# A change to a kernel

A Trainium2 kernel in raw Bass. Each change is traced through the code before it is run; then its result is given, and at the end why.

## The inputs

From the reference program:

~~~python
kernel_name = 'mk_gnn_resnorm_d1_gnn_r32_c59dbb'
_drawn_inputs = setup_inputs
def setup_inputs(seed: int=0):
    np.random.seed(seed)
    _w = jnp.asarray
    def _rec_inputs():
        import jax
        import jax.numpy as jnp
        _gk = jax.random.key(seed)
        x = -0.0003713 + 1 * jax.random.normal(jax.random.fold_in(_gk, 1), (3125, 256), jnp.float32)
        src = jax.random.randint(jax.random.fold_in(_gk, 2), (50000,), 0, 3125, jnp.int32)
        dst = jax.random.randint(jax.random.fold_in(_gk, 3), (50000,), 0, 3125, jnp.int32)
        _o = jnp.argsort(dst, stable=True)
        src = src[_o]
        dst = dst[_o]
        edge_type_8 = jax.random.randint(jax.random.fold_in(_gk, 12), (50000,), 0, 8, jnp.int32)
        return (x, src, dst, edge_type_8)
    x, src, dst, edge_type_8 = _rec_inputs()
    def _L0_gnn_setup():
        import jax, jax.numpy as jnp
        import numpy as np
        N, E = (50000, 25000)
        IN = HID = OUT = 256
        K = 3
        def _gcn_norm(edge_index, num_nodes):
            row, col = (edge_index[0], edge_index[1])
            deg = jax.ops.segment_sum(jnp.ones((edge_index.shape[1],), jnp.float32), col, num_segments=num_nodes)
            dis = jnp.where(deg > 0, jax.lax.rsqrt(jnp.maximum(deg, 1.0)), 0.0)
            return dis[row] * dis[col]
        def _tagconv(x, src, dst, norm, W, b):
            out = x @ W[0]
            h = x
            for k in range(1, K + 1):
                msg = norm[:, None] * h[src]
                h = jax.ops.segment_sum(msg, dst, num_segments=x.shape[0])
                out = out + h @ W[k]
            return out + b
        key = jax.random.key(seed)
        ks = jax.random.split(key, 9)
        s = 0.02
        return {'x': jax.random.normal(ks[0], (N, IN), dtype=jnp.float32), 'edge_index': jax.random.randint(ks[1], (2, E), 0, N, dtype=jnp.int32), 'edge_type': jax.random.randint(ks[2], (E,), 0, 8, dtype=jnp.int32), 'W1': jax.random.normal(ks[3], (K + 1, IN, HID), dtype=jnp.float32) * s, 'b1': jnp.zeros((HID,), dtype=jnp.float32), 'W2': jax.random.normal(ks[4], (K + 1, HID, HID), dtype=jnp.float32) * s, 'b2': jnp.zeros((HID,), dtype=jnp.float32), 'W3': jax.random.normal(ks[5], (K + 1, HID, OUT), dtype=jnp.float32) * s, 'b3': jnp.zeros((OUT,), dtype=jnp.float32)}
    _L0_gnn_all = _L0_gnn_setup()
    _L0_gnn_in = {k: v for k, v in _L0_gnn_all.items() if k in ('W1', 'b1', 'W2', 'b2', 'W3', 'b3')}
    del _L0_gnn_all
    return {'x': x, 'src': src, 'dst': dst, 'edge_type_8': edge_type_8, 'L0_gnn_W1': _L0_gnn_in['W1'], 'L0_gnn_b1': _L0_gnn_in['b1'], 'L0_gnn_W2': _L0_gnn_in['W2'], 'L0_gnn_b2': _L0_gnn_in['b2'], 'L0_gnn_W3': _L0_gnn_in['W3'], 'L0_gnn_b3': _L0_gnn_in['b3']}
def setup_inputs(seed=0):
    import zlib
    import numpy as np
    out = dict(_drawn_inputs(seed))
    spreads = {'L0_gnn_b1': (0.0, 0.544), 'L0_gnn_b2': (0.0, 0.1), 'L0_gnn_b3': (0.0, 0.1)}
    factors = {'L0_gnn_W1': 3.608}
    for name, (base, spread) in spreads.items():
        noise = np.random.default_rng([zlib.crc32(name.encode()), seed]).standard_normal(out[name].shape)
        drawn = base * np.exp(spread * noise) if base else spread * noise
        out[name] = jnp.asarray(drawn.astype(out[name].dtype))
    for name, factor in factors.items():
        out[name] = (out[name] * factor).astype(out[name].dtype)
    return out
~~~

## The kernel

This version passes the check below. Parts that the changes do not touch are left out, as marked.

~~~python
from contextlib import ExitStack
import concourse.bass as bass
from concourse import mybir
P = 128
N = 3125
E = 50000
F = 256
NT = 25
NP = NT * P
TAIL = N - (NT - 1) * P
WIN = 128
GRAN = 16
GD = 5
GS = 4
GW = GS * GD
TD = 19
ND = TD * P
DENSE = [*range(TD), NT - 1]
TAILAT = (NT - 1) * P
BH = GS * -(-ND // GW)
BT = TAILAT // GD
NTB = -(-N // GD) - BT
NW = BH + NTB
NG = -(-NW // GS)
NC = BH * GD
TC = TAILAT - BT * GD
NQ = 3
QW = 5
QK = -(-BH // P)
HALF = 64
GH = 32
GV = 5
PG = 2
PW = PG * GV
PF = PW - 1
NPAIR = -(-(N - ND) // (PG * GH))
NE = NPAIR * PW
NR = NE + NTB
NHOP = 2 * (NT - 1 - TD)
NGA = NHOP * PF
NST = GV * (NT - 1 - TD)
WG = WIN // GRAN
FULL = (GV - 1) * WG
NSLOT, NFIRST = 24, 16
SGW = 18
FIRST = {3: 2, 5: 5, 7: 7, 9: 10, 11: 12, 13: 15, 15: 17, 17: 20, 18: 22, 19: 25}
STEPS = {4: 5, 8: 10, 11: 15, 15: 20, 19: 25}
JZ = 1536
HP = 125
HN = N // HP
HV = HN + 1
KQ = 2
QB = 2 * QW + 1
MID = (GD - 1) / 2
VALID = MID * MID + 0.5
KEYS = NT * GD
BV = 8
NB = -(-NW // BV)
NO = 3
CST = 22
RULED = 25
OUTSIDE = 4096.0
LATER = (0, 2, 5, 9, 10, 15)
AHEAD = 4
EARLY = {("T", 0, 1): (2, 3), ("P", 0, 3, 1): (4, 5), ("P", 0, 3, 2): (6,)}
MARKS = {("T", 0, 1): 5, ("P", 0, 3, 0): 7, ("P", 0, 3, 2): 9}
AQ = (0, 1)
VL = 2
RB = 4
SC = 64.0
SV = 16.0
EPS = 1e-5
XC = (0, 3, 6, 9, 13, 17, 21, 24, 25)
NCH = -(-E // P)
PT = 9
LOW = 2.0 ** -5
HIGH = 60000.0
AMAX = 87.5
NAM = 4 * NT
ALU = mybir.AluOpType
ACT = mybir.ActivationFunctionType
AX = mybir.AxisListType
F32 = mybir.dt.float32
F16 = mybir.dt.float16
# ... lines 85 to 87 left out
def rows(t):
    return P if t < NT - 1 else TAIL
def schedule():
    out = [("T", 0, 0), ("T", 0, 1)]
    for t in range(NT):
        if t + 2 < NT:
            out.append(("T", 0, t + 2))
        out.append(("P", 0, 3, t))
    for L in range(3):
        for k in (2, 1, 0):
            done, at, turned, fresh = [], 0, 0, []
            steps = FIRST if (L, k) == (0, 2) else STEPS
            for i, t in enumerate(DENSE):
                out.append(("P", L, k, t))
                if k == 0 and L < 2:
                    out += [("P", L + 1, 3, c) for c in fresh]
                    fresh = done[turned:]
                    out += [("T", L + 1, c) for c in fresh]
                    turned = len(done)
                done.append(t)
                for s in range(at, steps.get(i, at)):
                    out.append(("G", L, k, s))
                    if last_step(s):
                        out.append(("P", L, k, tile_of(s)))
                        done.append(tile_of(s))
                        assert s == steps[i] - 1
                at = steps.get(i, at)
        if L < 2:
            out += [("P", L + 1, 3, c) for c in fresh]
            out += [(*what, c) for what in (("T", L + 1), ("P", L + 1, 3)) for c in done[turned:]]
    return out
def tile_of(s):
    return TD + s // GV
def last_step(s):
    return s % GV == GV - 1
def window(g, v):
    return g * GV + (v if g % PG == 0 else (v + 1) % GV)
def fetches(s):
    v, g = s % GV, P // GH * (s // GV)
    d = PF * (g // PG) + P // GH * v
    if v < GV - 1:
        return [(d + j, window(g + j, v)) for j in range(P // GH)]
    return [(d + j, window(g + PG * j, v)) for j in range(P // (GH * PG))]
def multiplied(s):
    v, g = s % GV, P // GH * (s // GV)
    share = PG if last_step(s) else 1
    d = PF * (g // PG) + P // GH * v
    return [(d + j // share, window(g + j, v)) for j in range(P // GH)]
def ring():
    slots, use, before = list(range(NFIRST)), {}, {}
    out = []
    for n in range(9 * NGA):
        if n == NGA:
            slots = list(range(NFIRST, NSLOT)) + slots
        b = slots.pop(0)
        slots.append(b)
        use[b] = use.get(b, 0) + 1
        out.append((b, use[b], before.get(b)))
        before[b] = n
    return out
def general_path(nc, x, edges, Ws, bb, vd, out, A8, bank, cst, dg, w, g, lnb, identf, onesf, S, s_msg):
    line = []
    region = A8[:, :, :].rearrange("p a b -> p (a b)")
    at = [0]
    def take(n, dt=F32):
        v = region[:, at[0]:at[0] + 4 * n].bitcast(dt)
        at[0] += 4 * n
        return v
# ... lines 156 to 168 left out
    def op(name, fn, inc=1):
        line.append((name, fn, inc))
    def loop(fns, lp):
        line.append(("loop", fns, lp))
    def opened(e):
        e.sem_inc(S["s_ld"], 1)
        e.sem_inc(S["s_turn"], 1)
# ... lines 176 to 186 left out
    DG = bank[7]
    op("pe", lambda e: e.matmul(DG[:, 0:NT], oh[:, 0:P], oh[:, 0:NT], start=True, stop=False, skip_group_check=True))
    loops = [0]
    def deg_dve(e, i, n0):
        e.wait_ge(S["s_ld"], i + n0 + 1)
        e.tensor_scalar(oh[:, 0:P], iot[:, 0:P], dlo[:, bass.ds(i, 1)], None, ALU.is_equal)
        e.tensor_scalar(oh[:, P:P + NT], iot[:, 0:NT], dhi[:, bass.ds(i, 1)], None,
                        ALU.is_equal).then_inc(S["s_lp"], 1)
    def deg_pe(e, i, n0):
        e.wait_ge(S["s_lp"], i + n0 + 1)
        e.matmul(DG[:, 0:NT], oh[:, 0:P], oh[:, P:P + NT], start=False, stop=False,
                 skip_group_check=True).then_inc(S["s_ld"], 1)
# ... lines 199 to 212 left out
    def turned(t):
        for c in range(2):
            op("pe", lambda e, c=c: e.transpose(bank[6][:, c * P:(c + 1) * P], gt[:, c * P:(c + 1) * P],
                                                identf[:, :]))
        op("dve", lambda e: e.tensor_copy(gTs[:, :, t * P:(t + 1) * P],
                                          bank[6][:, 0:F].rearrange("p (c m) -> p c m", c=2)))
    def project(L, k, t, acc, first):
        for c in range(2):
            op("pe", lambda e, c=c: e.matmul(acc, gTs[:, c, t * P:(t + 1) * P], Wf[:, c, k, :],
                                             start=(first and c == 0), stop=False, skip_group_check=True))
    def v_out(t, acc, b):
        op("dve", lambda e: e.tensor_scalar(wt, acc, cst[:, 0, t:t + 1], None, ALU.mult))
        op("sp", lambda e: e.dma_start(vd[b][t * P:(t + 1) * P, :], wt), 16)
# ... lines 226 to 230 left out
    for L in range(3):
# ... lines 232 to 246 left out
                def hop_dve(e, i, n0, q=q):
                    e.wait_ge(S["s_ld"], i + n0 + 1)
                    e.tensor_copy(smi[:, 0:1], srcI[:, bass.ds(i, 1)])
                    e.tensor_scalar(sm[:, 0:1], dstF[:, bass.ds(i, 1)], float(-q * PT * P), None,
                                    ALU.add).then_inc(S["s_lp"], 1)
                    e.wait_ge(S["s_lp"], 2 * i + n0 + n0 - NCH + 1)
                    e.tensor_scalar(oh, iot, sm[:, 0:1], None, ALU.is_equal).then_inc(S["s_lp"], 1)
                def hop_pool(e, i, n0, ms=s_msg[loops[0] - 1], src=vd[(k + 1) % 2 if k < 2 else 1]):
                    e.wait_ge(S["s_lp"], 2 * i + n0 + n0 - NCH + 1)
                    e.sem_inc(S["s_pl"], 1)
                    e.indirect_dma_start(msg, None, src[:, :],
                                         bass.IndirectOffsetOnAxis(ap=smi[:, 0:1], axis=0)).then_inc(ms, 16)
                def hop_pe(e, i, n0, ms=s_msg[loops[0] - 1], tiles=tiles, accs=accs):
                    e.wait_ge(S["s_lp"], 2 * i + n0 + n0 - NCH + 2)
                    e.wait_ge(ms, i * 16 + 16)
                    for n, t in enumerate(tiles):
                        mm = e.matmul(accs[t], oh[:, n * P:(n + 1) * P], msg, start=False, stop=False,
                                      skip_group_check=True)
                    mm.then_inc(S["s_ld"], 1)
# ... lines 266 to 318 left out
def low_half(acc, t):
    return (acc[:, F:512], P) if t < NT - 1 else (acc[HALF:P, 0:F], HALF)
def members(n):
    return (n,) if n < NT - 4 else (NT - 4, NT - 3) if n < NT - 2 else (NT - 2, NT - 1)
def turn(n):
    return min(n, NT - 4) + (n >= NT - 2)
def spot(n):
    return n % RB if n < NT - 4 else RB + n - (NT - 4) if n < NT - 2 else n - (NT - 2)
def groups_of(i):
    last = [-1] + [(P * (j + 1) - 1) // GW for j in range(TD)] + [NG - 1]
    return list(range(last[i] + 1, last[i + 1] + 1)) if i < len(DENSE) else []
def trailing(sched, empty, split):
    out = []
    held = None
    waiting = []
    def ends():
        return [("V",) + it[1:] for it in waiting]
    for it in sched:
# ... lines 337 to 341 left out
        L, k, t = it[1:]
# ... lines 343 to 345 left out
        if (L, k) == (0, 2):
            if t in DENSE:
                gs = [("B", gi) for gi in groups_of(DENSE.index(t) + 1)]
                out += gs[:empty] + waiting + gs[empty:split] + ends() + gs[split:] + [("A", DENSE.index(t))]
                waiting = []
            waiting.append(it)
# ... lines 352 to 359 left out
        if held and (L, k) != (0, 3):
            out.append(held)
            held = None
    return out
def bass_tag_gnn_layernorm(nc, x, table, heads, edges, Ws, bs, vd, vh, degd, out):
    SCHED = schedule()
    pe_no, v_no, t_no = {}, {}, {}
    n_of, free_of = {}, {}
    steps = 0
    for it in SCHED:
        if it[0] == "T":
            t_no[it[1:]] = len(t_no)
        elif it[0] == "G":
            if not last_step(it[3]):
                steps += 1
                free_of[it[1:]] = ("s_gm", steps)
        else:
            pe_no[it[1:]] = len(pe_no)
# ... lines 378 to 382 left out
    RING = ring()
    HOPS = [(L, k) for L in range(3) for k in (2, 1, 0)]
    for L, k in HOPS:
# ... lines 386 to 388 left out
    order = {(L, k): sorted(range(NT), key=lambda t: pe_no[(L, k, t)]) for L in range(3) for k in range(4)}
    vbuf = {(L, k): (L + 3 - k) % 2 for L in range(3) for k in (3, 2, 1)}
    with ExitStack() as ctx:
        def sb(name, shape, dt):
            return ctx.enter_context(nc.sbuf_tensor(name, shape, dt))
        def ps(name, shape, dt):
            return ctx.enter_context(nc.psum_tensor(name, shape, dt))
        def sem(name):
            return ctx.enter_context(nc.semaphore(name))
        A8 = sb("A8", [P, NT, NC], F8)
        AT = sb("AT", [P, NT, TC + HALF], F16)
        V = [sb(f"V{i}", [P, NT, 512], F16) for i in range(2)]
        SG = sb("SG", [P, NE, GH], F8)
        KS = sb("KS", [P, NR], I32)
        KD = sb("KD", [P, NR], F16)
# ... lines 404 to 407 left out
        GB = sb("GB", [P, NSLOT, 512], F16)
        gT = sb("gT", [P, NT, 2, 2, P], F16)
# ... lines 410 to 437 left out
        XT = [*(v1[:, 8192 + 512 * i:8704 + 512 * i].bitcast(F32) for i in range(9)),
              *(v1[:, 512 * i:512 * i + 512].bitcast(F32) for i in range(16))]
        g2 = GB[:, NFIRST:NSLOT, :].rearrange("p a b -> p (a b)")
        OB = w1[:, 0:NO * P * BV].rearrange("p (r u j v) -> p r u j v", r=NO, u=BV // VL, v=VL)
        iotaB = w1[:, 3072:3072 + P * VL].rearrange("p (j v) -> p j v", v=VL)
        KKb = w1[:, 3328:3328 + QK * P]
        OK = g2[:, 0:NO * KEYS * BV].rearrange("p (r u j v) -> p r u j v", r=NO, u=BV // VL, v=VL)
# ... lines 445 to 449 left out
        OH = v0[0:HP, 6400:6400 + HV * HALF].rearrange("p (u j v) -> p u j v", u=U2, v=VL)
        OQ = v0[0:HP, 8192:8192 + HV * QB].rearrange("p (u j v) -> p u j v", u=U2, v=VL)
        OG = v0[0:HP, 8704:8704 + HV * 4 * NPAIR].rearrange("p (u j v) -> p u j v", u=U2, v=VL)
# ... lines 453 to 459 left out
        G = g1[:, 8960:8960 + 4 * P * (QW + 1)].bitcast(I32).rearrange("p (q s e) -> p q s e", q=QW + 1, s=2)
# ... lines 461 to 466 left out
        for e, (L, k, t) in p_of.items():
# ... lines 468 to 479 left out
        PB = [bank[bank_of[e]] for e in range(len(p_of))]
        TB = bank[3:5]
        CB = bank[3]
        BB = bank[5:7]
        names = ("s_h s_w s_b s_cst s_cnt s_idx s_wk s_ki s_kt s_kb s_ka s_hs s_oh s_up s_og s_gc s_vis s_ev "
                 "s_ob s_dw s_dr s_dt s_wq s_wi s_deg s_dg s_sq s_cs s_whi s_wp s_ps s_a1 s_d1 s_a2 "
                 "s_v s_gx s_g s_tp s_th s_tl s_z s_ln s_sd s_o s_dd s_st s_ck s_pk s_flag s_turn s_lp "
                 "s_ld s_pl s_at s_at0 s_sg s_dl s_pc s_ps5 s_cp5 s_k5 s_t5 s_s5 s_gm s_nr s_wl").split()
        S = {n: sem(n) for n in names}
        t2 = w[:, 2:4, :]
        s_xl = [sem(f"s_xl{i}") for i in range(RB)]
        s_x = [sem(f"s_x{i}") for i in range(len(XC) - 1)]
        s_ol = [sem(f"s_ol{i}") for i in range(RB)]
        s_msg = [sem(f"s_msg{i}") for i in range(9 * NQ)]
        s_gl = [sem(f"s_gl{i}") for i in range(QW + 1)]
        s_vd = [sem(f"s_vd{i}") for i in range(2)]
        s_gb = [sem(f"s_gb{i}") for i in range(NSLOT)]
        block = ctx.enter_context(nc.Block())
        general = general_path(nc, x, edges, Ws, bb, vd, out, A8, bank, cst, dg, w, g, lnb, identf, onesf, S, s_msg)
        def ending(eng, name, landed=lambda: None):
            eng.wait_ge(S["s_flag"], 1)
            bad = eng.value_load(flag[0:1, 0:1], min_val=0, max_val=1)
            landed()
            with eng.If(bad != 0):
                general(eng, name)
        @block.sync
        def _(sp):
            def landed():
                for i in range(RB):
                    sp.wait_ge(s_ol[i], 16 * len(range(i, NT, RB)))
            def store(n):
                t = order[(2, 0)][n]
                sp.wait_ge(S["s_o"], n + 1)
                sp.dma_start(out[t * P:t * P + rows(t), :], g[0:rows(t), n % RB, :]).then_inc(s_ol[n % RB], 16)
            def keep(L, k, n):
                t = order[(L, k)][n]
                b = vbuf[(L, k)]
                sp.wait_ge(S["s_v"], v_no[(L, k, t)] + 1)
                if t < NT - 1:
                    sp.dma_start(vh[b][t * P:t * P + P, :], V[b][:, t, :]).then_inc(s_vd[b], 16)
                    return
                sp.dma_start(vh[b][t * P:t * P + HALF, 0:F], V[b][0:HALF, t, 0:F]).then_inc(s_vd[b], 16)
                sp.dma_start(vh[b][t * P:t * P + HALF, F:512], V[b][HALF:P, t, 0:F]).then_inc(s_vd[b], 16)
            def fetch_w(m):
                i = m
                L, c, k = 1 + m // 8, m // 4 % 2, m % 4
                if m >= RB:
                    sp.wait_ge(S["s_wq"], m - RB + 1)
                sp.dma_start(xr[:, i % RB, :], Ws[L][k, c * P:(c + 1) * P, :]).then_inc(s_xl[i % RB], 16)
            def fetch_x(n):
                i = 16 + n
                t = order[(2, 0)][n]
                sp.wait_ge(*((S["s_wq"], 16 + n - RB + 1) if n < RB else (S["s_z"], n - RB + 1)))
                sp.dma_start(xr[0:rows(t), i % RB, :], x[t * P:t * P + rows(t), :]).then_inc(s_xl[i % RB], 16)
            sp.dma_start(hI[:, 0:HN], heads.rearrange("(p i) -> p i", i=HN)).then_inc(S["s_h"], 16)
            for c in range(2):
                sp.dma_start(Wraw[:, 4 * c:4 * c + 4, :], Ws[0][:, c * P:(c + 1) * P, :].rearrange("k f n -> f k n"))\
                  .then_inc(S["s_w"], 16)
            def fetch_first(c):
                a, b = XC[c], XC[c + 1]
                if b == NT:
                    sp.dma_start(XT[a][0:TAIL, :], x[a * P:N, :]).then_inc(s_x[c], 16)
                    return
                at = 256 * a + 4096 if a < 9 else 256 * (a - 9)
                sp.dma_start(v1.bitcast(F32)[:, at:at + F * (b - a)].rearrange("p (t n) -> p t n", n=F),
                             x[a * P:b * P, :].rearrange("(t p) n -> p t n", p=P)).then_inc(s_x[c], 16)
# ... lines 546 to 552 left out
            sp.dma_start(dgT[:, :], degd.rearrange("(a b) -> a b", b=P)).then_inc(S["s_dt"], 16)
            sp.wait_ge(S["s_wl"], 2)
            for c in range(3, len(XC) - 1):
                fetch_first(c)
            for n in range(NT):
                keep(0, 3, n)
            for m in range(RB):
                fetch_w(m)
            for L, k in HOPS[:-1]:
                L, k = (L, k) if k else (L + 1, 3)
                for n in range(NT):
                    if k == 1 and L < 2 and n < 8:
                        if n + RB + 8 * L < 16:
                            fetch_w(n + RB + 8 * L)
                        else:
                            fetch_x(n - RB)
                    keep(L, k, n)
# ... lines 570 to 625 left out
            def picked(z, j, n, width, value=1.0):
                pool.affine_select(out=z, in_=z, compare_op=ALU.not_equal, fill=value, base=-NPAIR * j,
                                   pattern=[[-1, n], [0, width]], channel_multiplier=1).then_inc(S["s_pc"], 1)
# ... lines 629 to 641 left out
            def done5(ins):
                nonlocal steps5
                steps5 += 1
                ins.then_inc(S["s_ps5"], 1)
                pool.wait_ge(S["s_ps5"], steps5)
# ... lines 647 to 656 left out
            pool.tensor_copy(wf[0:NR, 0:P], G[0:NR, QW, 0, :]).then_inc(S["s_k5"], 1)
            done5(pool.tensor_copy(wf[0:NR, P:2 * P], G[0:NR, QW, 1, :]))
            pool.tensor_tensor(wf[0:NR, P:2 * P], wf[0:NR, P:2 * P], place, ALU.add).then_inc(S["s_k5"], 1)
# ... lines 660 to 686 left out
        def _(act):
# ... lines 688 to 706 left out
            act.wait_ge(S["s_gc"], 2)
            act.activation(per[:, :], bank[0][0:NR, 0:8], ACT.Copy).then_inc(S["s_cp5"], 1)
            for c in range(QK // KQ):
                act.wait_ge(S["s_kt"], c + 1)
                act.activation(KBb[:, KQ * P * c:KQ * P * (c + 1)], TB[1][:, 0:KQ * P], ACT.Copy).then_inc(S["s_ka"], 1)
            act.wait_ge(S["s_cst"], CST)
            act.activation(thS[:, 0:2], onesf[:, :], ACT.Sqrt)
            act.wait_ge(S["s_dg"], 1)
            act.activation(dg[:, 2, :], dg[:, 1, :], ACT.Sqrt).then_inc(S["s_sq"], 1)
            def columns(gi):
                n = min(GS, NW - gi * GS)
                act.wait_ge(S["s_vis"], gi + 1)
                z, at = (A8, gi * GW) if gi * GW < NC else (AT, gi * GW - NC)
                to = z[:, :, at:at + n * GD]
                act.activation(to.rearrange("p a (g w) -> p a g w", w=GD),
                               BB[gi % 2][:, 0:n * KEYS].rearrange("p (g a w) -> p a g w", a=NT, w=GD),
                               ACT.Copy, saturate=False).then_inc(S["s_ev"], 1)
            def last_rows(i):
                act.wait_ge(S["s_ev"], groups_of(i)[-1] + 1)
                if i == TD:
                    act.wait_ge(S["s_at0"], 1)
                    act.activation(AT[HALF:P, NT - 1, :], AT[0:HALF, NT - 1, :], ACT.Copy,
                                   scale=1.0 / SC).then_inc(S["s_at"], 1)
                    return
                act.activation(A8[HALF:P, NT - 1, i * P:(i + 1) * P], A8[0:HALF, NT - 1, i * P:(i + 1) * P], ACT.Copy,
                               scale=1.0 / SC, saturate=False).then_inc(S["s_at"], 1)
            columns(0)
            columns(1)
            act.wait_ge(S["s_cs"], 2)
            was = None
            for it in trailing(SCHED, 0, 2):
# ... lines 738 to 745 left out
                if it[0] == "A":
                    if it[1] + 1 < len(DENSE):
                        last_rows(it[1] + 1)
                    continue
                if it[0] == "T":
                    _, L, t = it
                    j = t_no[(L, t)]
                    act.wait_ge(S["s_tp"], j + 1)
                    act.activation(gT[:, t, :, 0, :], TB[j % 2][:, 0:F].rearrange("p (c m) -> p c m", c=2),
                                   ACT.Copy, scale=1.0 / SC).then_inc(S["s_th"], 1)
                    continue
                what, L, k, t = it
                e = pe_no[(L, k, t)]
                if what == "V":
# ... lines 760 to 762 left out
                    act.activation(V[vbuf[(L, k)]][0:r, t, 0:F], PB[e][0:r, 0:F], ACT.Copy,
                                   scale=1.0 / SC).then_inc(S["s_a2"], 1)
                    n = n_of[(L, k, t)]
                    if k == 1 and L < 2 and n < 8:
                        m = n + 8 * L
                        i = m
                        high = Whl[:, (L + 1) % 2, n // 4, n % 4, 0:F]
                        act.wait_ge(s_xl[i % RB], 16 * (i // RB + 1))
                        act.wait_ge(S["s_vis"], NG)
                        act.wait_ge(S["s_s5"], 2 + -(-NE // SGW))
                        act.activation(high, xr[:, i % RB, :], ACT.Copy, scale=SV).then_inc(S["s_wi"], 1)
                        act.wait_ge(S["s_wi"], 2 * m + 1)
                        if m >= 2:
                            act.wait_ge(S["s_wq"], m - 1)
                        act.activation(w[:, 2 + n % 2, :], high, ACT.Copy, scale=SC).then_inc(S["s_wi"], 1)
                    continue
                act.wait_ge(S["s_ps"], e + 1)
# ... lines 780 to 783 left out
                    sc = cst[0:r, 0, t:t + 1]
                elif L < 2:
                    sc = 1.0 / SV
                else:
                    sc = cst[0:r, 4, t:t + 1]
                act.activation(t1[0:r, e % RB, :], lo, ACT.Copy, scale=sc).then_inc(S["s_a1"], 1)
                if k == 0 and L == 2:
                    n = n_of[(L, k, t)]
                    ms = members(n)
                    if n != ms[-1]:
                        continue
                    lg = lnb[:, spot(ms[0]):spot(n) + 1, :]
                    act.wait_ge(S["s_ln"], turn(n) + 1)
                    act.activation(lg[:, :, 8:9], lg[:, :, 7:8], ACT.Sqrt).then_inc(S["s_sd"], 1)
                    act.wait_ge(S["s_nr"], turn(n) + 1)
                    for m in ms:
                        ln = lnb[0:rows(order[(2, 0)][m]), spot(m), :]
                        y = g[0:rows(order[(2, 0)][m]), m % RB, :]
                        act.activation(y, y, ACT.Identity, scale=ln[:, 9:10], bias=ln[:, 10:11]).then_inc(S["s_o"], 1)
            ending(act, "act")
        @block.tensor
        def _(pe):
            def emptied(was):
                if was[1] > 0:
                    pe.wait_ge(S["s_v"], v_no[was] + 1)
                else:
                    pe.wait_ge(S["s_d1"], pe_no[was] + 1)
            def build(gi):
                if gi == len(groups_of(0)):
# ... lines 813 to 815 left out
                for k in range(min(GS, NW - gi * GS)):
# ... lines 817 to 820 left out
                    mm = pe.matmul(BB[gi % 2][:, k * KEYS:(k + 1) * KEYS], OB[:, b % NO, vis % BV // VL, :, vis % VL],
                                   OK[:, b % NO, vis % BV // VL, :, vis % VL], start=(k == 0), stop=True, skip_group_check=True)
                mm.then_inc(S["s_vis"], 1)
            pe.wait_ge(S["s_cst"], 1)
            for i in range(HN):
                pe.wait_ge(S["s_oh"], 2 + (i >= 2 * (U2 // 2)))
                mm = pe.matmul(bank[0][0:HALF, 0:QB], OH[:, i // VL, :, i % VL], OQ[:, i // VL, :, i % VL],
                               start=(i == 0), stop=(i == HN - 1), skip_group_check=True)
            mm.then_inc(S["s_cnt"], 1)
            pe.wait_ge(S["s_cst"], 8)
            pe.wait_ge(S["s_up"], 1)
            for n, (m, a) in enumerate(((m_low, 1), (m_from, 0), (m_past, 2))):
                mm = pe.matmul(bank[7][:, 0:QW], m, upto[:, a:a + 2 * QW - 1:2], start=(n == 0), stop=(n == 2),
                               skip_group_check=True)
            mm.then_inc(S["s_cnt"], 1)
            pe.wait_ge(S["s_og"], 1)
            for i in range(HN):
# ... lines 838 to 868 left out
            def turned():
                pe.wait_ge(S["s_k5"], 2)
                for m in range(2):
                    mm = pe.transpose(bank[7][:, P + m * P:P + m * P + NR], wf[0:NR, m * P:(m + 1) * P],
                                      identf[0:NR, 0:NR])
                mm.then_inc(S["s_t5"], 1)
            pe.wait_ge(S["s_wl"], 2)
            def tail(L, k, acc):
                t, at = NT - 1, (NT - 1) * P
                hi, lo = acc[0:HALF, 0:F], acc[HALF:P, 0:F]
                for c in range(2):
                    pe.matmul(hi, gT[:, t, c, 0, 0:HALF], Whl[:, L % 2, c, k, 0:F], start=(c == 0),
                              stop=(k == 3 and c == 1), skip_group_check=True)
                    pe.matmul(lo, gT[:, t, c, 0, 0:HALF], Whl[:, L % 2, c, k, F:512], start=(c == 0), stop=False,
                              skip_group_check=True)
                for c in range(2):
                    mm = pe.matmul(lo, gT[:, t, c, 1, 0:HALF], Whl[:, L % 2, c, k, 0:F], start=False,
                                   stop=(k == 3 and c == 1), skip_group_check=True)
                return mm
            def project(L, k, t, acc):
                for c in range(2):
                    pe.matmul(acc[:, :], gT[:, t, c, 0, :], Whl[:, L % 2, c, k, :], start=(c == 0), stop=False,
                              skip_group_check=True)
                    mm = pe.matmul(acc[:, F:512], gT[:, t, c, 1, :], Whl[:, L % 2, c, k, 0:F], start=False,
                                   stop=(k == 3 and c == 1), skip_group_check=True)
                return mm
            def gather(L, k, st):
# ... lines 896 to 901 left out
                for j, (d, p) in enumerate(multiplied(st)):
                    if h == 0:
                        pe.wait_ge(S["s_s5"], 3 + p // SGW)
                    slot, use, _ = RING[NGA * h + d]
                    pe.wait_ge(s_gb[slot], 16 * use)
                    mm = pe.matmul(acc[GH * j:GH * j + GH, :], SG[:, p, :], GB[:, slot, :], start=False,
                                   stop=last_step(st), skip_group_check=True)
                mm.then_inc(S["s_ps" if last_step(st) else "s_gm"], 1)
            def work(it, within={}):
                if it[0] == "G":
                    gather(*it[1:])
                    return
                if it[0] == "T":
                    _, L, t = it
                    j = t_no[(L, t)]
                    if L == 0:
                        pe.wait_ge(S["s_gx"], t + 1)
                    else:
                        pe.wait_ge(S["s_g"], j - NT + 1)
                    if j >= 2:
                        pe.wait_ge(S["s_tl"], j - 1)
                    for c in range(2):
                        mm = pe.transpose(TB[j % 2][:, c * P:(c + 1) * P], g[:, j % RB, c * P:(c + 1) * P],
                                          identf[:, :])
                    mm.then_inc(S["s_tp"], 1)
                    return
                _, L, k, t = it
                e = pe_no[(L, k, t)]
                if k < 3 and t not in DENSE:
                    reckon(L, k, t)
                    return
                if (L, k, t) == (0, 2, 0):
                    pe.wait_ge(S["s_s5"], 2)
                if e in user:
                    emptied(p_of[user[e]])
                elif bank_of[e] > 4:
                    pe.wait_ge(S["s_ev"], len(groups_of(0)))
                if (L, k, t) == (0, 1, 0):
                    pe.wait_ge(S["s_ev"], NG)
                if L and (k, t) == (3, 0):
                    pe.wait_ge(S["s_wq"], 8 * L)
                if k == 3:
                    pe.wait_ge(S["s_tl"], t_no[(L, t)] + 1)
                acc = PB[e]
                mm = tail(L, k, acc) if t == NT - 1 else project(L, k, t, acc)
                if k < 3 and t == NT - 1:
                    src = V[vbuf[(L, k + 1)]]
                    if (L, k) == (0, 2):
                        pe.wait_ge(S["s_at"], len(DENSE))
                    for a in range(NT - 1):
                        pe.matmul(acc[0:HALF, 0:F], AT[:, a, TC:TC + HALF], src[:, a, 0:F], start=False, stop=False,
# ... lines 953 to 957 left out
                elif k < 3:
# ... lines 959 to 962 left out
                    for n, a in enumerate(order[(L, k + 1)] if t == 0 else range(NT)):
# ... lines 964 to 970 left out
                        if t == 0:
                            pe.wait_ge(S["s_v"], v_no[(L, k + 1, a)] + 1)
                        if a < NT - 1:
                            mm = pe.matmul(acc[:, :], A8[:, a, t * P:(t + 1) * P], src[:, a, :], start=False,
                                           stop=(n == NT - 1), skip_group_check=True)
                            continue
                        if (L, k) == (0, 2):
                            pe.wait_ge(S["s_at"], t + 1)
                        mm = pe.matmul(acc[:, 0:F], A8[:, a, t * P:(t + 1) * P], src[:, a, 0:F], start=False,
                                       stop=(n == NT - 1), skip_group_check=True)
                mm.then_inc(S["s_ps"], 1)
                reckon(L, k, t)
            def reckon(L, k, t):
                if (L, k, n_of[(L, k, t)]) == (2, 0, 13):
                    pe.wait_ge(S["s_ck"], 1)
                    pe.transpose(CB[0:15, 0:P], chk[:, 0:15], identf[:, :]).then_inc(S["s_pk"], 1)
                if (L, k, n_of[(L, k, t)]) == (2, 0, 19):
                    pe.wait_ge(S["s_ck"], 2)
                    pe.matmul(CB[0:1, 128:130], onesf[:, 0:1], chk[:, 15:17], start=True, stop=True)
                    pe.matmul(CB[0:1, 130:131], onesf[0:15, 0:1], chk[0:15, 21:22], start=True, stop=True)
                    pe.matmul(CB[0:1, 131:132], onesf[:, 0:1], chk[:, 22:23], start=True,
                              stop=True).then_inc(S["s_pk"], 1)
# ... lines 993 to 1011 left out
        def _(dve):
            kk = 0
            def link(ins):
                nonlocal kk
                kk += 1
                ins.then_inc(S["s_wk"], 1)
                dve.wait_ge(S["s_wk"], kk)
# ... lines 1019 to 1031 left out
            def headed(ap, u0, u1, n):
                return (ap.rearrange("p (u v) -> p u v", v=VL)[:, u0:u1, :].unsqueeze(2)
                        .broadcast_to([HP, u1 - u0, n, VL]))
            def marks(ap, u0, u1, n):
                return ap[0:HP, 0:n, :].unsqueeze(1).broadcast_to([HP, u1 - u0, n, VL])
# ... lines 1037 to 1053 left out
            def distance(q):
                dve.wait_ge(s_gl[q], 16)
                dve.tensor_tensor(gf[:, q * P:(q + 1) * P], G[:, q, 1, :], thr[:, 1, q:q + 1].broadcast_to([P, P]),
                                  ALU.subtract).then_inc(S["s_dl"], 1)
                dve.wait_ge(S["s_dl"], q + 1)
            def degrees(q):
                for i in range(GD):
                    at = 3072 + (GD * (q - len(AQ)) + i) * P
                    last = dve.tensor_scalar(v0[:, at:at + P], gf[:, q * P:(q + 1) * P], i - MID, None, ALU.is_equal,
                                             ALU.add, accum_out=dgw[:, q, i:i + 1])
                return last
            def keyed(c, half):
                n = KQ * P
                def part(ap, at):
                    return ap[:, at:at + n].rearrange("p (q e) -> p q e", q=KQ)
# ... lines 1069 to 1079 left out
            def kept(c):
                n = KQ * P
                dve.wait_ge(S["s_kt"], c + 1)
                dve.tensor_scalar(KKb[:, n * c:n * (c + 1)], TB[0][:, 0:n], MID - VALID, None,
                                  ALU.add).then_inc(S["s_kb"], 1)
# ... lines 1085 to 1101 left out
            def onehots(gi):
                nonlocal nb
                while nb < NB and BV * nb <= GS * (gi + 1) - 1:
# ... lines 1105 to 1110 left out
                    U = BV // VL
# ... lines 1112 to 1119 left out
            def dl_(ins):
                nonlocal nd
                nd += 1
                ins.then_inc(S["s_dd"], 1)
                dve.wait_ge(S["s_dd"], nd)
# ... lines 1125 to 1143 left out
            def chosen(c):
                p0, p1 = SGW * c, min(SGW * c + SGW, NE)
                if c == 0:
                    dve.wait_ge(S["s_s5"], 2)
                dve.tensor_tensor(SG[:, p0:p1, :], iotaB[:, 0:GH, 0].unsqueeze(1).broadcast_to([P, p1 - p0, GH]),
                                  KD[:, p0:p1].unsqueeze(2).broadcast_to([P, p1 - p0, GH]),
                                  ALU.is_equal, saturate=False).then_inc(S["s_s5"], 1)
# ... lines 1151 to 1153 left out
            def largest(col, ap, axis):
                nonlocal nst
                dve.tensor_reduce(stat[:, col:col + 1], ap, axis, ALU.max,
                                  apply_absolute_value=True).then_inc(S["s_st"], 1)
                nst += 1
            def verdict(part):
                if part == 0:
                    verdict_maxima()
                elif part == 1:
                    verdict_ranges()
                else:
                    dve.wait_ge(S["s_pk"], 2)
                    dl_(dve.tensor_copy(chk[0:1, 24:28], CB[0:1, 128:132]))
                    dl_(dve.tensor_tensor(chk[0:1, 28:32], chk[0:1, 24:28], want[:, 0:4], ALU.not_equal))
                    dve.tensor_reduce(flag[:, 0:1], chk[0:1, 28:32], AX.X, ALU.max).then_inc(S["s_flag"], 1)
# ... lines 1169 to 1185 left out
            def verdict_ranges():
                dve.wait_ge(S["s_pk"], 1)
                dl_(dve.tensor_reduce(chk[0:15, 18:19], CB[0:15, 0:P], AX.X, ALU.max))
                dl_(dve.tensor_scalar(chk[0:15, 19:20], chk[0:15, 18:19], LOW, None, ALU.is_ge))
                dl_(dve.tensor_scalar(chk[0:15, 20:21], chk[0:15, 18:19], HIGH, None, ALU.is_le))
                dve.tensor_tensor(chk[0:15, 21:22], chk[0:15, 19:20], chk[0:15, 20:21],
                                  ALU.mult).then_inc(S["s_ck"], 1)
            def turned():
                dve.wait_ge(S["s_t5"], 1)
                dve.tensor_copy(KS[:, :], bank[7][:, P:P + NR]).then_inc(S["s_s5"], 1)
                dve.tensor_copy(KD[:, :], bank[7][:, 2 * P:2 * P + NR]).then_inc(S["s_s5"], 1)
            def tail_keys():
                s_, d_ = KS[:, NE:NR], KD[:, NE:NR]
                ai, bi = tk[:, 0, :].bitcast(I32), tk[:, 1, :].bitcast(I32)
                dl, sq, kf = tk[:, 2, :], tk[:, 3, :], tk[:, 4, :]
                dve.wait_ge(S["s_s5"], 2)
                link(dve.tensor_scalar(ai, s_, 7, None, ALU.logical_shift_right))
                link(dve.tensor_scalar(bi, s_, P - 1, None, ALU.bitwise_and))
# ... lines 1204 to 1210 left out
            for it in trailing(SCHED, 4, 6):
# ... lines 1212 to 1221 left out
                        chosen(it[1])
                    if it[1] == 2:
                        tail_keys()
                    continue
                if it[0] == "T":
                    _, L, t = it
                    j = t_no[(L, t)]
                    dve.wait_ge(S["s_th"], j + 1)
                    dve.scalar_tensor_tensor(gT[:, t, :, 1, :], gT[:, t, :, 0, :], -SC,
                                             TB[j % 2][:, 0:F].rearrange("p (c m) -> p c m", c=2),
                                             ALU.mult, ALU.add).then_inc(S["s_tl"], 1)
                    if L:
                        largest(9 * NT + j, gT[:, t, :, 0, :], AX.XY)
                    continue
                what, L, k, t = it
                e = pe_no[(L, k, t)]
                r = low_half(PB[e], t)[1]
                hi = PB[e][0:r, 0:F]
                lt = t1[0:r, e % RB, :]
# ... lines 1241 to 1245 left out
                if what == "V":
# ... lines 1247 to 1269 left out
                    if k < 3 and L > 0 and nam < NAM:
                        a_, i_ = nam // 4, nam % 4
                        dve.tensor_reduce(ast[:, nam:nam + 1], A8[:, a_, NC // 4 * i_:NC // 4 * (i_ + 1)].bitcast(U8), AX.X,
                                          ALU.max).then_inc(S["s_st"], 1)
                        nam += 1
                        nst += 1
                    continue
                if k > 0:
                    if (L, k) == (0, 1):
                        largest(v_no[(0, 3, t)], vb[:, t, 0:F], AX.X)
                    dve.wait_ge(S["s_a1"], e + 1)
                    dve.scalar_tensor_tensor(hi, hi, cst[0:r, 1, t:t + 1], lt, ALU.mult,
                                             ALU.add).then_inc(S["s_d1"], 1)
                elif L < 2:
                    j = t_no[(L + 1, t)]
                    dve.wait_ge(S["s_a1"], e + 1)
                    dl_(dve.scalar_tensor_tensor(t2[0:r, n % 2, :], bb[0:r, L, :], cst[0:r, 2, t:t + 1],
                                                 lt, ALU.mult, ALU.add))
                    dve.scalar_tensor_tensor(we, hi, SC / SV, t2[0:r, n % 2, :], ALU.mult,
                                             ALU.add).then_inc(S["s_d1"], 1)
                    dve.wait_ge(S["s_d1"], e + 1)
                    dve.wait_ge(S["s_tp"], j - RB + 1)
                    dve.tensor_scalar(g[0:r, j % RB, :], we, 0.0, None, ALU.max).then_inc(S["s_g"], 1)
                else:
                    if n in (10, 16, 21):
                        verdict((n - 10) // 5)
                    for m in (n,) if n < NT - 2 else (n, n + 1) if n == NT - 2 else ():
                        z, i = rows(order[(2, 0)][m]), 16 + m
                        dve.wait_ge(s_xl[i % RB], 16 * (i // RB + 1))
                        dve.tensor_tensor(t2[0:z, m % 2, :], xr[0:z, i % RB, :], bb[0:z, 2, :],
                                          ALU.add).then_inc(S["s_z"], 1)
# ... lines 1301 to 1323 left out
                    dve.scalar_tensor_tensor(lg[:, :, 10:11], lg[:, :, 6:7], -2.0, lg[:, :, 11:12], ALU.mult,
                                             ALU.mult).then_inc(S["s_nr"], 1)
            ending(dve, "dve")
def kernel(**inputs):
# ... lines 1328 to 1337 left out
    at = _np.arange(0, E, GRAN)[:, None] + _np.arange(WIN)[None, :]
# ... lines 1339 to 1347 left out
    ap = {k: nc.dram_tensor("in_" + k, v.shape, _mybir.dt.from_np(v.dtype), kind="ExternalInput").ap()
          for k, v in arrays.items()}
    out = nc.dram_tensor("out_0", (N, F), _mybir.dt.float32, kind="ExternalOutput").ap()
    degd = nc.dram_tensor("degd", (NP,), _mybir.dt.float32, kind="Internal").ap()
    vd = [nc.dram_tensor(f"vd{i}", (NP, F), _mybir.dt.float32, kind="Internal").ap() for i in range(2)]
    vh = [nc.dram_tensor(f"vh{i}", (TAILAT + HALF, 2 * F), _mybir.dt.float16, kind="Internal").ap() for i in range(2)]
# ... lines 1354 to 1358 left out
~~~

## The check

Each version is built for the chip and then run in the instruction-level simulator with its race detector on. The run must end, and the outputs must be finite and agree with the reference within bounds. A version can fail by a data race, a semaphore race, a deadlock, NaN or inf, wrong values, a read of memory that it has not written, or a refusal by the build. The simulator fills memory that was never written with NaN and refuses most reads of bytes that still belong to an earlier tile.

## Change 1, to the kernel above

~~~diff
--- before.py
+++ after.py
@@ -116,6 +116,8 @@
             out += [("P", L + 1, 3, c) for c in fresh]
             out += [(*what, c) for what in (("T", L + 1), ("P", L + 1, 3)) for c in done[turned:]]
     return out
+def by_queue(L, t):
+    return L > 0 and t < NT - 2
 def tile_of(s):
     return TD + s // GV
 def last_step(s):
@@ -363,12 +365,14 @@
     return out
 def bass_tag_gnn_layernorm(nc, x, table, heads, edges, Ws, bs, vd, vh, degd, out):
     SCHED = schedule()
-    pe_no, v_no, t_no = {}, {}, {}
+    pe_no, v_no, t_no, x_no, turn_no = {}, {}, {}, {}, {}
     n_of, free_of = {}, {}
     steps = 0
     for it in SCHED:
         if it[0] == "T":
-            t_no[it[1:]] = len(t_no)
+            turn_no[it[1:]] = len(turn_no)
+            numbers = x_no if by_queue(*it[1:]) else t_no
+            numbers[it[1:]] = len(numbers)
         elif it[0] == "G":
             if not last_step(it[3]):
                 steps += 1
@@ -484,16 +488,21 @@
         names = ("s_h s_w s_b s_cst s_cnt s_idx s_wk s_ki s_kt s_kb s_ka s_hs s_oh s_up s_og s_gc s_vis s_ev "
                  "s_ob s_dw s_dr s_dt s_wq s_wi s_deg s_dg s_sq s_cs s_whi s_wp s_ps s_a1 s_d1 s_a2 "
                  "s_v s_gx s_g s_tp s_th s_tl s_z s_ln s_sd s_o s_dd s_st s_ck s_pk s_flag s_turn s_lp "
-                 "s_ld s_pl s_at s_at0 s_sg s_dl s_pc s_ps5 s_cp5 s_k5 s_t5 s_s5 s_gm s_nr s_wl").split()
+                 "s_ld s_pl s_at s_at0 s_sg s_dl s_pc s_xg s_xh s_xl s_ps5 s_cp5 s_k5 s_t5 s_s5 s_gm s_nr s_wl").split()
         S = {n: sem(n) for n in names}
         t2 = w[:, 2:4, :]
         s_xl = [sem(f"s_xl{i}") for i in range(RB)]
+        s_xt = [sem(f"s_xt{i}") for i in range(2)]
         s_x = [sem(f"s_x{i}") for i in range(len(XC) - 1)]
         s_ol = [sem(f"s_ol{i}") for i in range(RB)]
         s_msg = [sem(f"s_msg{i}") for i in range(9 * NQ)]
         s_gl = [sem(f"s_gl{i}") for i in range(QW + 1)]
         s_vd = [sem(f"s_vd{i}") for i in range(2)]
         s_gb = [sem(f"s_gb{i}") for i in range(NSLOT)]
+        split = [w[:, i, :].bitcast(F16).rearrange("p (c h m) -> p c h m", c=2, h=2) for i in range(2)]
+        def landings(L, t):
+            return 16 * len([key for key, i in x_no.items()
+                             if i <= x_no[(L, t)] and n_of[(key[0] - 1, 0, key[1])] % 2 == n_of[(L - 1, 0, t)] % 2])
         block = ctx.enter_context(nc.Block())
         general = general_path(nc, x, edges, Ws, bb, vd, out, A8, bank, cst, dg, w, g, lnb, identf, onesf, S, s_msg)
         def ending(eng, name, landed=lambda: None):
@@ -520,6 +529,12 @@
                     return
                 sp.dma_start(vh[b][t * P:t * P + HALF, 0:F], V[b][0:HALF, t, 0:F]).then_inc(s_vd[b], 16)
                 sp.dma_start(vh[b][t * P:t * P + HALF, F:512], V[b][HALF:P, t, 0:F]).then_inc(s_vd[b], 16)
+            def flip(L, t):
+                if by_queue(L, t):
+                    n = n_of[(L - 1, 0, t)]
+                    sp.wait_ge(S["s_xl"], x_no[(L, t)] + 1)
+                    sp.dma_start_transpose(gT[:, t].rearrange("p c h m -> p (c h) m"),
+                                           split[n % 2].rearrange("p c h m -> p (c h m)")).then_inc(s_xt[n % 2], 16)
             def fetch_w(m):
                 i = m
                 L, c, k = 1 + m // 8, m // 4 % 2, m % 4
@@ -560,6 +575,13 @@
                 fetch_w(m)
             for L, k in HOPS[:-1]:
                 L, k = (L, k) if k else (L + 1, 3)
+                if k == 3:
+                    for n in range(NT):
+                        flip(L, order[(L - 1, 0)][n])
+                        if n:
+                            keep(L, k, n - 1)
+                    keep(L, k, NT - 1)
+                    continue
                 for n in range(NT):
                     if k == 1 and L < 2 and n < 8:
                         if n + RB + 8 * L < 16:
@@ -749,6 +771,12 @@
                     continue
                 if it[0] == "T":
                     _, L, t = it
+                    if by_queue(L, t):
+                        n = n_of[(L - 1, 0, t)]
+                        act.wait_ge(S["s_xg"], x_no[(L, t)] + 1)
+                        act.activation(split[n % 2][:, :, 0, :], g[:, n % 2, :].rearrange("p (c m) -> p c m", c=2),
+                                       ACT.Copy, scale=1.0 / SC).then_inc(S["s_xh"], 1)
+                        continue
                     j = t_no[(L, t)]
                     act.wait_ge(S["s_tp"], j + 1)
                     act.activation(gT[:, t, :, 0, :], TB[j % 2][:, 0:F].rearrange("p (c m) -> p c m", c=2),
@@ -913,6 +941,8 @@
                     return
                 if it[0] == "T":
                     _, L, t = it
+                    if by_queue(L, t):
+                        return
                     j = t_no[(L, t)]
                     if L == 0:
                         pe.wait_ge(S["s_gx"], t + 1)
@@ -921,7 +951,8 @@
                     if j >= 2:
                         pe.wait_ge(S["s_tl"], j - 1)
                     for c in range(2):
-                        mm = pe.transpose(TB[j % 2][:, c * P:(c + 1) * P], g[:, j % RB, c * P:(c + 1) * P],
+                        at = j % RB if L == 0 else 2 + j % 2
+                        mm = pe.transpose(TB[j % 2][:, c * P:(c + 1) * P], g[:, at, c * P:(c + 1) * P],
                                           identf[:, :])
                     mm.then_inc(S["s_tp"], 1)
                     return
@@ -940,7 +971,9 @@
                     pe.wait_ge(S["s_ev"], NG)
                 if L and (k, t) == (3, 0):
                     pe.wait_ge(S["s_wq"], 8 * L)
-                if k == 3:
+                if k == 3 and by_queue(L, t):
+                    pe.wait_ge(s_xt[n_of[(L - 1, 0, t)] % 2], landings(L, t))
+                elif k == 3:
                     pe.wait_ge(S["s_tl"], t_no[(L, t)] + 1)
                 acc = PB[e]
                 mm = tail(L, k, acc) if t == NT - 1 else project(L, k, t, acc)
@@ -1225,13 +1258,21 @@
                     continue
                 if it[0] == "T":
                     _, L, t = it
+                    if by_queue(L, t):
+                        n = n_of[(L - 1, 0, t)]
+                        dve.wait_ge(S["s_xh"], x_no[(L, t)] + 1)
+                        dve.scalar_tensor_tensor(split[n % 2][:, :, 1, :], split[n % 2][:, :, 0, :], -SC,
+                                                 g[:, n % 2, :].rearrange("p (c m) -> p c m", c=2),
+                                                 ALU.mult, ALU.add).then_inc(S["s_xl"], 1)
+                        largest(9 * NT + turn_no[(L, t)], split[n % 2][:, :, 0, :], AX.XY)
+                        continue
                     j = t_no[(L, t)]
                     dve.wait_ge(S["s_th"], j + 1)
                     dve.scalar_tensor_tensor(gT[:, t, :, 1, :], gT[:, t, :, 0, :], -SC,
                                              TB[j % 2][:, 0:F].rearrange("p (c m) -> p c m", c=2),
                                              ALU.mult, ALU.add).then_inc(S["s_tl"], 1)
                     if L:
-                        largest(9 * NT + j, gT[:, t, :, 0, :], AX.XY)
+                        largest(9 * NT + turn_no[(L, t)], gT[:, t, :, 0, :], AX.XY)
                     continue
                 what, L, k, t = it
                 e = pe_no[(L, k, t)]
@@ -1281,15 +1322,24 @@
                     dve.scalar_tensor_tensor(hi, hi, cst[0:r, 1, t:t + 1], lt, ALU.mult,
                                              ALU.add).then_inc(S["s_d1"], 1)
                 elif L < 2:
-                    j = t_no[(L + 1, t)]
+                    earlier = order[(L, 0)][n - 2] if n > 1 else 0
                     dve.wait_ge(S["s_a1"], e + 1)
                     dl_(dve.scalar_tensor_tensor(t2[0:r, n % 2, :], bb[0:r, L, :], cst[0:r, 2, t:t + 1],
                                                  lt, ALU.mult, ALU.add))
+                    if n > 1 and by_queue(L + 1, earlier):
+                        dve.wait_ge(s_xt[n % 2], landings(L + 1, earlier))
                     dve.scalar_tensor_tensor(we, hi, SC / SV, t2[0:r, n % 2, :], ALU.mult,
                                              ALU.add).then_inc(S["s_d1"], 1)
                     dve.wait_ge(S["s_d1"], e + 1)
-                    dve.wait_ge(S["s_tp"], j - RB + 1)
-                    dve.tensor_scalar(g[0:r, j % RB, :], we, 0.0, None, ALU.max).then_inc(S["s_g"], 1)
+                    if by_queue(L + 1, t):
+                        dve.wait_ge(S["s_tp"], NT)
+                        if x_no[(L + 1, t)] > 1:
+                            dve.wait_ge(S["s_xh"], x_no[(L + 1, t)] - 1)
+                        dve.tensor_scalar(g[:, n % 2, :], we, 0.0, None, ALU.max).then_inc(S["s_xg"], 1)
+                        continue
+                    j = t_no[(L + 1, t)]
+                    dve.wait_ge(S["s_tp"], j - 1)
+                    dve.tensor_scalar(g[0:r, 2 + j % 2, :], we, 0.0, None, ALU.max).then_inc(S["s_g"], 1)
                 else:
                     if n in (10, 16, 21):
                         verdict((n - 10) // 5)
~~~

### Trace

1. The hunks in order.
- `by_queue(L, t)`: true for L of 1 or 2 and t from 0 to 22.
- Numbering: `t_no` keeps layer 0 and tiles 23 and 24. `x_no` takes the others, and `turn_no` takes all.
- Names: `s_xg`, `s_xh`, `s_xl` are added to `S`, and the list `s_xt` has two. `split[i]` is an F16 view of `w[:, i, :]`, and `landings` gives a count.
- SP: `flip` waits `s_xl`, transposes `split[n % 2]` into `gT[:, t]`, and increments `s_xt[n % 2]`. The k == 3 hop loop alternates `flip` and `keep`.
- ACT: for a by-queue T it waits `s_xg`, reads `g[:, n % 2]`, writes the high half, and increments `s_xh`.
- PE: it skips by-queue T items. Layers 1 and 2 otherwise read `g` slots 2 and 3. `project` for k == 3 waits `s_xt`.
- DVE, T item: waits `s_xh`, writes the low half, increments `s_xl`, and runs `largest`.
- DVE, P item with k == 0 and L < 2: a new wait on `s_xt` for tile n-2 before `we`, then `g[:, n % 2]` and `s_xg`, or slots 2 and 3 with `s_tp`.

2. Shapes and the transpose. A row of `w` is viewed elsewhere as 256 F32, so its F16 view has 512 elements, which is c=2, h=2, m=128. The operand is [128, 512] of 2-byte data. It is issued from SP, the destination is SBUF, and 128 is a multiple of 16. The Trainium skill's page "DMA: Bandwidth & Descriptors" asks for these: HWDGE, a 2-byte dtype, an SBUF destination. All transposes come from SP, so there is one stream. Chunk (c h) of `split` goes to plane (c h) of `gT[:, t]`, with m on partitions, which matches what `project` reads.

3. Semaphore names. `S["s_xl"]` is separate from the Python list `s_xl`, whose names are `s_xl0` to `s_xl3`. `fetch_w` and `fetch_x` use the list and the new code uses the dictionary. No mix-up.

4. The order of tiles for (L, 0). DENSE is 0..18 and 24. STEPS is {4: 5, 8: 10, 11: 15, 15: 20, 19: 25}. The P order is 0,1,2,3,4,19,5,6,7,8,20,9,10,11,21,12,13,14,15,22,16,17,18,24,23. So n of 0 to 22 are by-queue tiles. T items are emitted in the order of `done`, which is the same order, so `x_no` is n for layer 1 and 23+n for layer 2.

5. Does the first trip work? At n=0, DVE has no `s_xt` wait. It writes `we`, waits `s_d1`, waits `s_tp` at 25 (all layer-0 transposes, so the old readers of `g` are done), writes `g[:, 0]`, and increments `s_xg` to 1. ACT then waits `s_xg` 1, so its write of `split[0]` comes after the read of `we` by the maximum. `s_xh` orders the DVE low half, and `s_xl` orders the DMA. The assignment of `we` is left out. The new wait and the shared parity suggest that it is `w[:, n % 2]`, but the wait below exists whatever it names.

6. Is `gT[:, t]` free when the DMA writes it? Its last readers are the matmuls of P(L, 0, t). DVE waited `s_a1` at e+1, after ACT waited `s_ps` at e+1, before it produced `s_xg`. The chain to `s_xl` covers them.

7. Now the new wait on tile n-2: `dve.wait_ge(s_xt[n % 2], landings(L + 1, earlier))`. The question is whether T of n-2 always precedes P of n on the DVE's list. In `schedule`, one dense pass with k == 0 emits P(L,0,t), then P(L+1,3,c) for the old `fresh`, then T for `done[turned:]`, then sets `turned = len(done)`, and only then runs `done.append(t)`.
- i=0: P(0), no T; done=[0].
- i=1: P(1), T(0).
- i=2: P(2), T(1). P n=2 needs T n=0, emitted at i=1. Good.
- i=3: P(3), T(2).
- i=4: P(4), T(3), turned=4; done gains 4. `steps.get(4)` is 5, so G 0..4 run and the last gives P(19), n=5; done gains 19.
- i=5: P(5), n=6, and only after it T(4) and T(19), which are n=4 and n=5.
Thus P with n=6 precedes T with n=4.

8. What does P with n=6 wait for? `earlier = order[(L, 0)][4]` is tile 4, and by_queue(1, 4) is true. `landings(1, 4)` counts x of 0 to 4 with even n, which is n = 0, 2, 4, so it is 16·3 = 48. The wait is `s_xt[0]` at 48.

9. Who makes the third landing? `flip(1, 4)` on SP waits `S["s_xl"]` at 5. The fifth increment of `s_xl` comes only from the DVE's T item for tile 4, behind P(0, 0, 5) on the same in-order DVE stream. The other even landings, n=0 and n=2, give 32. The later n=6 needs the blocked item itself. So 48 cannot be reached.

10. Could `trailing` put T(1, 4) before P(0, 0, 5) for the DVE? It is partly left out. Printed lines walk `sched` forwards and append. `waiting` takes only (0, 2) items, and a `held` item is appended once (L, k) is not (0, 3). Nothing printed advances a later T, and the printed parts defer no (0, 0) P. The old code tolerated this order: its ring had RB=4 slots and the wait was `s_tp` at j - RB + 1, so a T two tiles back could still be pending. The old wait on `s_tp` also named PE work, not the DVE's own.

11. Might another path avoid it in layer 0? `steps` is FIRST only for (L, k) == (0, 2), so (0, 0) uses STEPS. The `s_xh` wait for n=6 is `x_no - 1` = 5, which is ACT's T of n=4. ACT reaches it only after its own P(5), and the `s_xt` wait in front of it could not be met.

12. Remaining places. PE, DVE T and ACT counts use matching `x_no`. Slots 2 and 3 of `g` for tiles 24 and 23 of layer 1 use j = 25 and 26 with `s_tp` at 24 and 25, both behind real layer-0 transposes. SP alternates `flip(n)` and `keep(n-1)`. V of n-1 in hop (1, 3) needs landings of n-1 only, so SP adds no cycle of its own. The weight casts on ACT use `w[:, 2 + n % 2]`, apart from `split`.

13. Weighing. No race, refusal or bad value turned up before layer 0's seventh tile of hop (0, 0). There DVE waits for a DMA that waits for a later DVE instruction. This is certain on every schedule given the printed list order. The forecast is a deadlock at `s_xt[0]` ≥ 48. The remaining doubt is the unseen part of `trailing`.

Verdict before the run: it deadlocks (chance of passing: 6 in 100).

### Result

The version deadlocked.

~~~text
DeadlockException: Deadlock detected!
simulate(): machine quiescent with 17 timeline(s) still parked — deadlock:
  Core 0: DVE waits for SP, SP waits for DVE.
  The program has branches, so an instruction said to be still to come may never run.
  Core 0: DVE is stuck at I-19426 (TensorScalarPtr, kernel.py:1331): s_xt0 (Sem173) is 32 and must be >= 48. SP I-259 (DmaTransposeAnt, kernel.py:536) would add 16, but SP is stuck at it; 21 more instructions would add to it.
  Core 0: SP is stuck at I-259 (DmaTransposeAnt, kernel.py:536): s_xl (Sem160) is 4 and must be >= 5. DVE 
~~~

## Trying a fix

Steps 7 to 9 found it: `s_xt0` at 32 against 48 is P(0, 0, 5) waiting for the third even landing, and `s_xl` at 4 against 5 is `flip(1, 4)`; the cut message ends there. `schedule` must put T of n-2 before P of n, also at 9, 12 and 16.

~~~diff
--- before.py
+++ after.py
@@ -99,9 +99,11 @@
             steps = FIRST if (L, k) == (0, 2) else STEPS
             for i, t in enumerate(DENSE):
+                early = done[turned:-1] if k == 0 and L < 2 else []
+                out += [("T", L + 1, c) for c in early]
                 out.append(("P", L, k, t))
                 if k == 0 and L < 2:
                     out += [("P", L + 1, 3, c) for c in fresh]
                     fresh = done[turned:]
-                    out += [("T", L + 1, c) for c in fresh]
+                    out += [("T", L + 1, c) for c in fresh[len(early):]]
                     turned = len(done)
                 done.append(t)
~~~

Every P of n now follows T of n-2 in both layers, and the order of P items and all numbering stay as they were. `flip` of n-2 also sits behind `keep` of n-4 on SP; P(L+1, 3) of n-4 precedes P of n everywhere, so no cycle remains if `trailing` emits its V at once, as is likely. Left-out waits on `s_tp`, and races that the deadlock hid, are the remaining risk. Chance of passing: 80 in 100.

The patched version passed the check.

The pass confirms that the cycle is gone with the wait on `s_xt` kept, and that no left-out wait on `s_tp` blocks the run; the patched version was not run on a chip. The patch cures the fault. "also at 9, 12 and 16" means tiles, whose n are 11, 15 and 20. The change is kept whole; ACT and DVE now do the T item of the dense tile in front of a burst (4, 8, 11 and 15) before the next dense P. No other place to mend shows.

## Why change 1 failed

The deciding rule is in the code: an increment placed behind a wait on one in-order engine cannot satisfy that wait, even when it travels through a DMA on SP. The Trainium skill calls VectorE's queue strict FIFO, so a chip would hang too (not run).

Before the change, four slots of `g` let the wait reach back only to the T item of n-4, which stands ahead of P of n in every burst.

The trace in hindsight. The forecast was right. Steps 7 to 9 decided it, and they hold.

Step 12 is false at "V of n-1 in hop (1, 3) needs landings of n-1 only". P(1, 3, 3) is emitted at i=5 behind P(0, 0, 5), which itself waits for the landing of n=4, so V of n=3 needs that too. `flip` of n=4 precedes `keep` of n=3, so this alone closes no cycle, and the patched version keeps that order and passes.

Step 10 rested on the left-out lines of `trailing`; the message settles that doubt for this item. Step 5's placing of `we` is a guess from left-out lines.

To carry over. When a wait is added for the result of an item some positions back, list the consumer's own instruction order through every burst of the schedule. Check that every instruction of the consumer on which the awaited increment depends, directly or through other engines or a DMA, stands before the wait.
